# A change to a kernel

A Trainium2 kernel in raw Bass. Each change is traced through the code before it is run; then its result is given, and at the end why.

## The inputs

From the reference program:

~~~python
kernel_name = 'mk_gnn_preln_d4_gnn_r8_22ed6f'
~~~

The reference program's inputs, by name, type and shape:

~~~text
x: float32 [6250, 64]
src: int32 [200000]
dst: int32 [200000]
edge_attr_16: float32 [200000, 16]
edge_attr_8: float32 [200000, 8]
edge_weight: float32 [200000]
L0_gnn_W: float32 [3, 64, 64]
L0_gnn_b: float32 [3, 64]
L1_gnn_W1: float32 [64, 80]
L1_gnn_W2: float32 [64, 64]
L1_gnn_att_l: float32 [64]
L1_gnn_att_r: float32 [64]
L1_gnn_bias: float32 [64]
L1_gnn_ln_gamma: float32 [64]
L1_gnn_ln_beta: float32 [64]
L2_gnn_W1: float32 [136, 64]
L2_gnn_b1: float32 [64]
L2_gnn_W2: float32 [64, 64]
L2_gnn_b2: float32 [64]
L3_gnn_W: float32 [64, 64]
L3_gnn_attn_l: float32 [64]
L3_gnn_attn_r: float32 [64]
L3_gnn_bias: float32 [64]
~~~

## The kernel

This version passes the check below. Parts that the changes do not touch are left out, as marked.

~~~python
import math
from contextlib import ExitStack
import numpy as np
import concourse.bass as bass
from concourse import mybir
F32 = mybir.dt.float32
I32 = mybir.dt.int32
BF16 = mybir.dt.bfloat16
ALU = mybir.AluOpType
ACT = mybir.ActivationFunctionType
AX = mybir.AxisListType
P = 128
N_NODES = 6250
N_EDGES = 200000
D = 64
LAYERS = 3
D16, D8 = 16, 8
T = -(-N_NODES // P)
TP = -(-T // 4) * 4
NB = T + 1
KC = -(-N_EDGES // (P * 32)) * 32
SLAB = 16
GE = 2 * P
BODY = 16
LAG = 8
CA = 4
BODY_A = 8
NGR = KC // 2
NCH = NGR // BODY
NG = -(-(-(-N_EDGES // GE) + T - 1) // BODY) * BODY
PLACED = [2, 3, 5, 9, 15, 15]
ACT_BINS = 28
NS = 2 * 1024
SCHED = 7
SCHED_A = 4
PAY = 32
NO_DST = 8192
W_AT, SRC_AT, DST_AT, E16_AT, E8_AT = 0, 1, 2, 3, 19
ROW = D + 1
NGA = KC // CA
NA = -(-(-(-N_EDGES // (CA * P)) + T - 1) // BODY_A) * BODY_A
ITER_A = NA // BODY_A
RING_A = 8
PEELED_A = 9
RING = 4
COLS = RING * 2 * BODY
# ... lines 47 to 53 stand in the diff
SLOTS = 8
TILES_A_STEP = 4
STEPS_N = TP // 4
PAD_TILES = TP - T
NO_SCORE = -2.0 ** 60
BIG = 2.0 ** 100
START = 2.0 ** 90
# ... lines 61 to 73 stand in the diff
C_MID = C_PAD + PAD_TILES
C_ROW = C_MID + NB
# ... lines 76 to 79 left out
def need(eng, sem, value):
    if isinstance(value, int) and value <= 0:
        return
    eng.wait_ge(sem, value)
class Own:
    def __init__(self, eng, sem):
        self.eng, self.sem, self.n = eng, sem, 0
    def wait(self):
        need(self.eng, self.sem, self.n)
    def count(self, instruction):
        instruction.then_inc(self.sem, 1)
        self.n = self.n + 1
def build(nc, d, out):
    with ExitStack() as ctx:
        def sb(name, shape, dt=F32):
            return ctx.enter_context(nc.sbuf_tensor(name, shape, dt))
# ... lines 96 to 103 stand in the diff
        UZ = area[:, UZ_START:Y_START].rearrange("p (h t c) -> p h t c", h=2, c=D)
# ... lines 105 to 112 stand in the diff
        GA = area[:, G_START:GA_END].rearrange("p (s c) -> p s c", c=ROW)
        GA_groups = area[:, G_START:GA_END].rearrange("p (g s c) -> p g s c", s=CA, c=ROW)
        ACC = sb("ACC", [P, TP, ROW])
        small = {n: sb("n_" + n, [P, TP]) for n in
                 ("arg", "res", "r", "q", "a", "b", "c", "e", "er", "s")}
        args3, res3 = sb("args3", [P, 3, TP]), sb("res3", [P, 3, TP])
        sums_of = ACC[:, :, :].rearrange("p t c -> p (t c)")[:, 0:TP * D].rearrange("p (t c) -> p t c", c=D)
        W = sb("W", [P, 2 * NG])
        DL = sb("DL", [P, 2 * NG])
# ... lines 122 to 127 stand in the diff
        z_flat = Z[:, :, :].rearrange("p t c -> p (t c)")
        pack_at = TP * D - 2 * PIECE * PAY
        pack_buf = [z_flat[:, pack_at + h * PIECE * PAY:pack_at + (h + 1) * PIECE * PAY].rearrange("p (s c) -> p s c", c=PAY)
                    for h in range(2)]
        table_parts = UZ[:, :, :, :].rearrange("p h t c -> p (h t c)").bitcast(BF16)[:, 0:TP * 3 * D].rearrange(
            "p (t k c) -> p t k c", k=3, c=D)
# ... lines 134 to 140 stand in the diff
                                                       ("ends", "starts", "extra", "has", "floors", "first_grp"))
        cum_a = sb("cum_a", [P, NB])
        grp_i = sb("grp_i", [P, 3, NB], I32)
        TI = area[:, 0:NG]
        TIA = sb("TIA", [P, NA])
# ... lines 146 to 154 stand in the diff
        ident, tri = const[:, C_ID:C_ID + P], const[:, C_TRI:C_TRI + P]
        iota, ones = const[:, C_IOTA:C_IOTA + P], const[:, C_ONE:C_ONE + P]
        bins, groups = const[:, C_BIN:C_BIN + NB], const[:, C_GRP:C_GRP + SCHED]
# ... lines 158 to 197 left out
        RES = sb("RES", [P, LAG + NA + BODY_A])
# ... lines 199 to 250 left out
        packed = nc.dram_tensor("packed", (P, NS, PAY), F32).ap()
        e8_items = nc.dram_tensor("e8_items", (P, NG * 2 * D8), F32).ap()
        packed_rows = packed.rearrange("p s c -> (p s) c")
# ... lines 254 to 267 stand in the diff
        sched_made, sched_stored, sched_loaded = sem("sched_made"), sem("sched_stored"), sem("sched_loaded")
        pos_made = sem("pos_made")
# ... lines 270 to 272 left out
        unpacked = sem("unpacked")
# ... lines 274 to 278 left out
        table_made, table_stored = sem("table_made"), sem("table_stored")
# ... lines 280 to 297 left out
        GCN, ATT, MLP = "gcn", "att", "mlp"
# ... lines 299 to 302 left out
        ITEMS_BEFORE = [sum(n_items(m) for m in range(n)) for n in range(PASSES)]
# ... lines 304 to 311 left out
        def steps(eng, body, lag, on_chip=False):
            for u in range(BODY):
                body(u, 0, on_chip)
            if on_chip:
                with nc.Fori(1, NCH, engines=[eng.engine], hint_back_edge=True) as i:
                    body(None, i, True)
            with nc.Fori(NCH if on_chip else 1, ITER, engines=[eng.engine], hint_back_edge=True) as i:
# ... lines 319 to 325 stand in the diff
                for u in range(BODY_A):
                    body(u, first)
            with nc.Fori(2, ITER_A, engines=[eng.engine], hint_back_edge=True) as i:
# ... lines 329 to 331 left out
        class Tiles:
            def __init__(self, words, bits):
                self.words, self.bits = words, bits
            def __getitem__(self, at):
                return self.words[at] >> self.bits
        class Slots:
            def __init__(self, words):
                self.words = words
            def __getitem__(self, at):
                return self.words[at] & 63
        loads = [0]
        def values(eng, what, n, top):
            loads[0] += 1
# ... lines 345 to 352 stand in the diff
            if u % 4 == 2 or (u == 0 and isinstance(i, int)):
                eng.wait_ge(rows_here, (quad[(u + 2) // 4 if u else 0] & 1023) + (ROWS_BEFORE[n] + 1))
        def ds(start, size):
            return slice(start, start + size) if isinstance(start, int) else bass.ds(start, size)
        block = ctx.enter_context(nc.Block())
        @block.sync
        def _(sp):
            sp.dma_start(const[:, :], d["constants"]).then_inc(s_const, 16)
            sp.dma_start(dst_raw, d["dst"]).then_inc(s_dst, 16)
# ... lines 362 to 366 left out
            for h in range(2):
# ... lines 368 to 375 left out
                for k in range(h * D8, P, 2 * D8):
                    small_loads.append((we_f[k:k + D8, h, :], d["w2_1"][2 * D:2 * D + D8, :]))
            sp.wait_ge(cleared, 1)
            for to, what in small_loads:
                sp.dma_start(to, what).then_inc(s_w, 16)
# ... lines 381 to 390 stand in the diff
            sp.wait_ge(pos_made, 1)
            for h in range(2):
                sp.dma_start(slab[:, h, :, :], d["payload"][:, h * SLAB:(h + 1) * SLAB, :]).then_inc(slab_in[h], 16)
                sp.dma_start(slab_pos[:, h, :], pos[:, h * SLAB:(h + 1) * SLAB]).then_inc(slab_in[h], 16)
            for j in range(len(PLACED)):
                sp.wait_ge(pos_made, j + 1)
                with sp.Fori(max(sum(PLACED[:j]), 1), sum(PLACED[:j + 1])) as i:
                    for h in range(2):
                        sp.wait_ge(scattered[h], i * (16 * SLAB))
                        at = i * (2 * SLAB) + h * SLAB
                        sp.dma_start(slab[:, h, :, :], d["payload"][:, bass.ds(at, SLAB), :]).then_inc(slab_in[h], 16)
                        sp.dma_start(slab_pos[:, h, :], pos[:, bass.ds(at, SLAB)]).then_inc(slab_in[h], 16)
# ... lines 403 to 412 stand in the diff
                        end = min(BODY // 2 * (h + 1), fetched(n))
                        for q in range(BODY // 2 * h, end):
                            sp.wait_ge(gathered[LANDS[n]][q], i * 32 + (landed(n) + 32))
                            if PLAN[n][0] != ATT or q % 2 == 1:
                                sp.sem_inc(rows_here, 1)
                        if not last:
                            indices(i + 1, h)
                    for q in range(fetched(n), BODY):
                        if PLAN[n][0] == GCN:
                            sp.wait_ge(taken[q - fetched(n)], i + (n * NCH + 1))
                        else:
                            sp.wait_ge(taken_e, i + 1)
                        sp.sem_inc(rows_here, 1)
# ... lines 426 to 430 left out
            sp.wait_ge(out_made, 1)
            full = N_NODES // P
            sp.dma_start(out[0:full * P, :].rearrange("(t p) c -> p t c", p=P), X[:, 0:full, :]).then_inc(out_stored, 16)
            sp.dma_start(out[full * P:N_NODES, :], X[0:N_NODES - full * P, full, :]).then_inc(out_stored, 16)
            sp.wait_ge(out_stored, 32)
        @block.gpsimd
        def _(pool):
# ... lines 438 to 445 left out
            for n, (kind, kb) in enumerate(PLAN):
                used, before_n, each, late = {GCN: (agg_ready, ITEMS_BEFORE[n], 1, 0), ATT: (zr_ready, kb, 1, 0),
                                              MLP: (h_done, kb, 3, 2)}[kind]
                pool.wait_ge(table_stored, 16 * (n + 1))
                def gathers(i, slot):
                    for h in range(2):
                        pool.wait_ge(idx_ready[h], i * 16 + 16 * (n * NCH + 1))
# ... lines 453 to 476 left out
        def _(v):
# ... lines 478 to 491 left out
            def reduce64(to, what):
                own.wait()
                own.count(v.tensor_reduce(to, what, AX.X, ALU.add))
            def tt(to, a, b, op):
                own.wait()
                own.count(v.tensor_tensor(to, a, b, op))
# ... lines 498 to 509 left out
                own.count(v.memset(w, 0.0))
            own.wait()
# ... lines 512 to 519 stand in the diff
            v.wait_ge(s_dst, 16)
            own.count(v.tensor_scalar(pos_hi, dst_raw, 7, None, ALU.logical_shift_right))
            own.wait()
            v.tensor_scalar(bucket, pos_hi, float(T), None, ALU.min).then_inc(bucket_made, 1)
            v.wait_ge(bucket_made, 1)
            low = NB - ACT_BINS
            at0 = own.n
# ... lines 527 to 562 left out
            def item_words(ks, cum_of, bits, top, to):
                n_j = ks.shape[-1]
                by_tile = [P, n_j, T]
                before = before_flat[:, 0:n_j * T].rearrange("p (j t) -> p j t", t=T)
                f0, f1 = sched_f[:, 0, 0:n_j], sched_f[:, 1, 0:n_j]
                tt(before, cum_of[:, 0:T].unsqueeze(1).to_broadcast(by_tile), ks.unsqueeze(2).to_broadcast(by_tile), ALU.is_le)
                reduce64(f0, before)
                tt(before, before, extra[:, 0:T].unsqueeze(1).to_broadcast(by_tile), ALU.mult)
                reduce64(f1, before)
                tt(f1, ks, f1, ALU.subtract)
                ts(f1, f1, float(top), None, ALU.min)
                own.wait()
                own.count(v.scalar_tensor_tensor(to, f0, float(1 << bits), f1, ALU.mult, ALU.add))
# ... lines 576 to 590 stand in the diff
                c0, c1 = c1, c1 + units * 2 * SLAB
                here = slice(c0, c1)
                ps_mask, ps_scan = bank[3][:, 0:c1 - c0], bank[4][:, 0:c1 - c0]
                at0 = own.n
                with v.Fori(0, NB) as b:
# ... lines 596 to 619 left out
            at0 = own.n
            first, items_a = RES[:, LAG:LAG + NA], gid[:, 0:NA]
# ... lines 622 to 654 left out
            v.tensor_copy(ve[:, :], ps_x[1][:, 8:8 + D16]).then_inc(unpacked, 1)
            v.wait_ge(unpacked, 1)
# ... lines 657 to 691 left out
            def product_starts():
                own.wait()
                v.tensor_copy(small["res"][:, 0:1], small["r"][:, 0:1]).then_inc(mm_src, 1)
# ... lines 695 to 716 left out
            def run_pass(n):
# ... lines 718 to 727 left out
                def one_hot(g, u, q):
                    need(v, agg_ready, g + (gb - 7))
                    v.tensor_tensor(OHB[:, q, :, :], iota_b[:, :].unsqueeze(1).to_broadcast([P, 2, P]),
                                    DLw[:, 2 * u:2 * u + 2].unsqueeze(2).to_broadcast([P, 2, P]),
                                    ALU.is_equal).then_inc(oh_ready, 1)
# ... lines 733 to 743 stand in the diff
                    if u == 0:
                        v.wait_ge(code_ready, i + (n * (NCH + 1) + 1))
                    for tile in range(u * TILES_A_STEP, min((u + 1) * TILES_A_STEP, T)):
                        need(v, tile_used, j + max(tile - SLOTS + 1, 0))
                        v.tensor_scalar(tile_hot(tile), code, float(tile), None, ALU.is_equal).then_inc(tile_ready, 1)
                def take_rows(i):
                    v.wait_ge(tile_used, i * T + (n * NCH * T + T))
# ... lines 751 to 757 left out
                def choose_e(i):
                    need(v, code_spread_e, i)
                    at = i * (2 * BODY) + (2 * BODY - ON_CHIP_E)
                    move(chosen_e, SRC[:, ds(at, ON_CHIP_E)]).then_inc(chosen_ready_e, 1)
                def tile_hots_e(i, u):
# ... lines 763 to 765 left out
                    for tile in here:
                        need(v, tile_used_e, i * T + max(tile - RING_E + 1, 0))
                        v.tensor_scalar(tile_hot_e(tile), code_e, float(tile), None, ALU.is_equal).then_inc(tile_ready_e, 1)
# ... lines 769 to 774 left out
                def hidden(g, r, col):
# ... lines 776 to 778 left out
                    v.tensor_tensor(H[:, r, :, :], ps_e[r % 2][:, 0:2 * D].rearrange("p (s c) -> p s c", s=2),
                                    G_groups[:, bass.ds(col, 1), :, 0:D].rearrange("p a s c -> p (a s) c"), ALU.add).then_inc(h_done, 1)
# ... lines 781 to 797 left out
                def add_up(g, r, t):
# ... lines 799 to 805 left out
                    v.tensor_tensor(acc, acc, ps_a[r % 2][:, 0:ROW], ALU.add).then_inc(acc_done, 1)
                lag = {GCN: 1, MLP: 7}[kind]
                def step(u, i, t, cols, quad, on_chip):
# ... lines 809 to 813 left out
                    if kind == MLP:
                        first = hidden(g - 4, (u - 4) % 4, cols[u - 4 + LAG]) if live(4) else iter(())
# ... lines 816 to 831 left out
                        if on_chip and u == 13:
                            take_rows_e(i)
                        return
                    if on_chip:
                        tile_hots(i, u)
# ... lines 837 to 843 stand in the diff
                        add_up(g - lag, (u - lag) % 8, t[u - lag + LAG])
                def split_attributes(i):
                    need(v, el_ready, i * BODY + eb)
                    v.wait_ge(e8_in, i * 16 + 16)
                    raw = EB[:, :, :]
                    three = [P, BODY, 3, 2 * D8]
                    first, second, last = E8P[:, :, 0:6:2, :], E8P[:, :, 1:6:2, :], E8P[:, :, 6:8, :]
                    e0 = i * 4 + 1
                    v.tensor_copy(first, raw.unsqueeze(2).to_broadcast(three)).then_inc(split_done, 1)
# ... lines 853 to 855 left out
                    v.tensor_copy(second, e8_rest[:, :, :].unsqueeze(2).to_broadcast(three)).then_inc(split_done, 1)
# ... lines 857 to 861 left out
                def windows(i):
# ... lines 863 to 866 left out
                    if not last:
                        if kind == MLP:
                            split_attributes(i)
                        move(DLw[:, :], DL[:, bass.ds(i * (2 * BODY), 2 * BODY)]).then_inc(win_done, 1)
                    v.wait_ge(win_done, i + (WINDOWS[n] + (0 if last else 1)))
                def body(u, i, on_chip):
# ... lines 873 to 886 stand in the diff
                if n > 0:
                    if n != 1:
                        steps(v, body, lag, on_chip=True)
                        v.wait_ge(acc_done, gb + NG)
# ... lines 891 to 895 left out
                    at0 = own.n
                    for lo, hi, on_chip in ((1, NCH, True), (NCH, ITER, False)):
# ... lines 898 to 901 left out
                        at0 = at0 + UNPACK_A_OPS[0] * (hi - lo)
                        own.n = at0
                    for u in range(lag):
                        body(u, ITER, False)
                    v.wait_ge(acc_done, gb + NG)
                    v.wait_ge(unpacked, 2 * (ITER + ITER_A) + 1)
# ... lines 908 to 929 stand in the diff
                slope = SLOPES[n]
                sr = small_ring
                own_score = EAV if n == 3 else MASK
                def own_scores(g, u, r, words):
                    need(v, v_ready, g * 2 + (2 * kb - 14))
                    if u % 4 == 0:
                        v.wait_ge(rows_here, (words[u + 3 + LAG] & 511) + (ROWS_BEFORE[n] + 1))
                    scores = GA_groups[:, bass.ds(words[u + LAG] & 63, 1), :, D].rearrange("p a s -> p (a s)")
                    v.tensor_tensor(EL[:, r, :], scores, own_score[:, ds(g * CA, CA)], ALU.add).then_inc(el_ready, 1)
# ... lines 939 to 947 left out
                def node_score(g, r, t):
                    need(v, of_edge, g + (kb - 7))
                    move(pair[:, r, 0:1], small["er"][:, bass.ds(t, 1)]).then_inc(b_done, 1)
# ... lines 951 to 959 left out
                def shift(g, r, u):
                    last, first = pair[:, (r - 1) % 8, 1:2], RESw[:, u + LAG:u + LAG + 1]
# ... lines 962 to 980 left out
                def weigh(g, r, slot):
                    v.wait_ge(p_ready, g + (kb + 1))
                    got = GA_groups[:, bass.ds(slot, 1), :, 0:D].rearrange("p a s c -> p (a s) c")
                    v.tensor_tensor(ZR_A[:, r % 2, :, 0:D], got,
                                    ZR_A[:, r % 2, :, D].unsqueeze(2).to_broadcast([P, CA, D]), ALU.mult).then_inc(zr_ready, 1)
# ... lines 986 to 992 left out
                def windows(i):
                    last = isinstance(i, int) and i == ITER_A
                    need(v, oh_ready, i * BODY_A + gb)
                    if not last:
                        move(DLw[:, :], DLA[:, ds(i * (CA * BODY_A), CA * BODY_A)]).then_inc(win_done, 1)
                    need(v, shift_ready, i * BODY_A + (kb - 2) if not isinstance(i, int) or i > 0 else kb)
                    move(RESw[:, :], RES[:, ds(i * BODY_A, BODY_A + LAG)]).then_inc(win_done, 1)
# ... lines 1000 to 1024 left out
                def body(u, i):
                    for u in range(BODY_A) if u is None else [u]:
                        if u == 0:
                            windows(i)
                            body.words = values(v, sched_a[0:1, ds(i * BODY_A, BODY_A + LAG)], BODY_A + LAG, T * 512 + 511)
                        step(u, i, body.words)
                clear_sums()
                steps_a(v, body, 5)
                v.wait_ge(acc_done, gb + NA)
                v.wait_ge(rows_here, ROWS_BEFORE[n + 1])
            def three_parts(parts, what, rest):
                own.wait()
                own.count(v.tensor_copy(parts[0], what))
                tt(rest, what, parts[0], ALU.subtract)
                own.wait()
# ... lines 1040 to 1046 stand in the diff
            layer_input()
            q_, r_, a_, b_, c_, e_, s_ = (nodes(small[k]) for k in ("q", "r", "a", "b", "c", "e", "s"))
# ... lines 1049 to 1112 left out
            reduce64(args3[:, 2, :], Z[:, :, :])
            own.wait()
            ask(v.tensor_scalar(nodes(A), args3[:, 2, :], 1e-30, None, ALU.max))
            own.count(v.tensor_copy(a_, nodes(R)))
# ... lines 1117 to 1123 stand in the diff
                    buf = pack_buf[h]
                    half = BODY // 2
                    v.wait_ge(pack_in[h], j * (16 * half) + 16 * half)
                    v.wait_ge(unpacked, j * 2 + (h + 1))
                    at = ds((j * 2 + h) * PIECE, PIECE)
# ... lines 1129 to 1144 stand in the diff
                for h in range(2):
                    buf = pack_buf[h]
                    half = BODY_A // 2
                    v.wait_ge(pack_in[h], j * (16 * half) + (16 * half + 8 * BODY * ITER))
                    v.wait_ge(unpacked, j * 2 + (2 * ITER + h + 1))
                    at = ds((j * 2 + h) * PIECE, PIECE)
                    tile_of = TIA[:, ds((j * 2 + h) * half, half)].unsqueeze(2).to_broadcast([P, half, CA])
# ... lines 1152 to 1154 left out
                    local = DLA[:, at].rearrange("p (g s) -> p g s", s=CA)
                    own.count(v.scalar_tensor_tensor(local, tile_of, -float(P), local, ALU.mult, ALU.add))
                    reduce64(EAV[:, at], prod16[:, :, :])
                    own.count(v.tensor_scalar(MASK[:, at], DLA[:, at], 0.0, None, ALU.is_lt))
                    stt(MASK[:, at], DLA[:, at], float(P - 1), MASK[:, at], ALU.is_gt, ALU.add)
                    ts(MASK[:, at], MASK[:, at], NO_SCORE, None, ALU.mult)
                    own.wait()
                    v.tensor_tensor(EAV[:, at], EAV[:, at], MASK[:, at], ALU.add).then_inc(unpacked, 1)
# ... lines 1163 to 1170 stand in the diff
            for layer in range(LAYERS):
                if layer:
                    product_ends()
                    reduce64(args3[:, 2, :], U[:, :, :])
# ... lines 1175 to 1179 left out
                    tt(r_, res3[:, 1, :], s_, ALU.mult)
                    own.count(v.tensor_copy(a_, res3[:, 2, :]))
# ... lines 1182 to 1193 stand in the diff
                tt(Z[:, :, :], sums_of, sums_of, ALU.mult)
                reduce64(args3[:, 0, :], Z[:, :, :])
                if layer + 1 < LAYERS:
                    stt(Z[:, :, :], sums_of, 0.0, sums_of, ALU.max, ALU.mult)
# ... lines 1198 to 1225 left out
            def attention(n):
# ... lines 1227 to 1232 left out
                v.memset(Y[:, T:TP, D:ROW], NO_SCORE).then_inc(table_made, 1)
# ... lines 1234 to 1250 left out
            v.tensor_copy(small["c"][:, 0:1], small["r"][:, 0:1]).then_inc(table_made, 1)
# ... lines 1252 to 1268 left out
        def _(a):
# ... lines 1270 to 1335 left out
                def body(u, i):
                    for u in range(BODY_A) if u is None else [u]:
                        if not isinstance(i, int) or 0 <= BODY_A * i + u - 1 < NA:
                            matrices(i * BODY_A + (u - 1), (u - 1) % 4, (u - 1) % 8)
                        if not isinstance(i, int) or 0 <= BODY_A * i + u - 3 < NA:
                            weights(i * BODY_A + (u - 3), (u - 3) % 8)
                steps_a(a, body, 3)
            def mlp_pass(n):
# ... lines 1344 to 1366 left out
                def load_e8(i):
                    need(a, split_done, i * 4)
                    a.dma_start(EB[:, :, :].rearrange("p g c -> p (g c)"),
                                e8_items[:, ds(i * (BODY * 2 * D8), BODY * 2 * D8)]).then_inc(e8_in, 16)
                def body(u, i, on_chip, last=False):
                    if u is None or u == 0:
                        body.quad = quads_of(a, i)
                    for u in range(BODY) if u is None else [u]:
                        if not isinstance(i, int) or 0 <= BODY * i + u - 1 < NG:
                            if u > 0:
                                need_rows(a, n, body.quad, u - 1, i)
                            transposed(i * BODY + (u - 1), (u - 1) % 8)
                        if u == 1 and not last:
                            load_e8(i + 1)
                        if on_chip:
                            if u < BODY - 1:
                                tiles(i, u + 1)
                            if u == BODY - 2:
                                codes(i + 1)
                            if u == BODY - 1:
                                tiles(i + 1, 0)
                a.wait_ge(quads_made, 1)
                for h in range(2):
                    a.wait_ge(e8_out[h], 16 * ITER)
# ... lines 1391 to 1402 left out
            def code_made(n, i):
                a.wait_ge(code_spread, i + (n * (NCH + 1) + 1))
                need(a, tile_ready, i * T + n * NCH * T)
                a.activation(code, ps_code[:, 0:ON_CHIP * P], ACT.Identity, bias=own_row).then_inc(code_ready, 1)
# ... lines 1407 to 1410 left out
            def second_pass():
                half = BODY_A // 2
                def fetch(j):
                    group = values(a, sched_a[0:1, ds(j * BODY_A + LAG, BODY_A)], BODY_A, T * 512 + 511)
                    for h in range(2):
                        a.wait_ge(unpacked, j * 2 + (2 * ITER + h))
                        for k in range(half):
                            a.dma_start(pack_buf[h][:, CA * k:CA * k + CA, :],
                                        packed_groups_a[:, bass.ds(group[h * half + k] & 511, 1), :, :].rearrange(
                                            "p a s c -> p (a s) c")).then_inc(pack_in[h], 16)
                a.wait_ge(table_made, 2)
# ... lines 1422 to 1426 left out
                with a.Fori(1, NCH) as i:
                    fetch(i + 4)
                    code_made(1, i + 1)
                for j in range(NCH + 4, ITER_A):
                    fetch(j)
# ... lines 1432 to 1438 stand in the diff
                        for k in range(half):
                            a.dma_start(pack_buf[h][:, 2 * k:2 * k + 2, :],
                                        packed_groups[:, bass.ds(group[h * half + k] & 1023, 1), :, :].rearrange("p a s c -> p (a s) c")).then_inc(pack_in[h], 16)
                def store_e8(j):
                    for h in range(2):
                        a.wait_ge(pack_in[h], j * (16 * half) + 16 * half)
# ... lines 1445 to 1486 stand in the diff
                b = NB - ACT_BINS - 1 + j
                need(a, signs_summed, j - 1)
# ... lines 1489 to 1494 left out
            for layer in range(LAYERS):
# ... lines 1496 to 1508 left out
                else:
                    a.wait_ge(sched_loaded, 32)
# ... lines 1511 to 1522 left out
        def _(pe):
# ... lines 1524 to 1557 left out
            def gcn_pass(n):
                def spread(i):
                    pe.wait_ge(chosen_ready, i + (n * (NCH + 1) + 1))
# ... lines 1561 to 1565 left out
                def rows_from_table(i, u):
# ... lines 1567 to 1569 left out
                    for tile in range(u * TILES_A_STEP, min((u + 1) * TILES_A_STEP, T)):
                        pe.wait_ge(tile_ready, i * T + (n * NCH * T + tile + 1))
                        for c in range(ON_CHIP):
                            o = pe.matmul(ps_rows[c // 2][:, c % 2 * 3 * D:(c % 2 + 1) * 3 * D],
                                          tile_hot(tile)[:, c * P:(c + 1) * P],
                                          table_parts[:, tile, :, :].rearrange("p k c -> p (k c)"),
                                          start=tile == 0 and c % 2 == 0, stop=tile == T - 1 and c % 2 == 1)
                        o.then_inc(tile_used, 1)
# ... lines 1578 to 1584 stand in the diff
                            rows_from_table(i, u)
                        if on_chip and u == 13:
                            spread(i + 1)
                        pe.wait_ge(oh_ready, g + (ITEMS_BEFORE[n] + 1))
                        sums(g, u % 8, u % 2, n, [G_groups[:, bass.ds(body.cols[u], 1), c, 0:D].rearrange("p a c -> p (a c)")
                                                  for c in range(2)], D)
                steps(pe, body, 0, on_chip=True)
# ... lines 1592 to 1603 stand in the diff
                pe.wait_ge(oh_ready, g + (ITEMS_BEFORE[n] + 1))
# ... lines 1605 to 1636 left out
                def body(u, i):
                    for u in range(BODY_A) if u is None else [u]:
                        def live(back):
                            return not isinstance(i, int) or 0 <= BODY_A * i + u - back < NA
                        g = i * BODY_A + u
                        if live(1):
                            transposes_a(g - 1, (u - 1) % 4, (u - 1) % 8)
                        if live(4):
                            sums_a(g - 4, (u - 4) % 4, (u - 4) % 8)
                        if live(1):
                            matrix(g - 1, (u - 1) % 8)
                        if live(2):
                            to_edges(g - 2, (u - 2) % 8)
# ... lines 1650 to 1710 left out
            pe.wait_ge(sched_loaded, 32)
# ... lines 1712 to 1777 left out
~~~

## The check

Each version is built for the chip and then run in the instruction-level simulator with its race detector on. The run must end, and the outputs must be finite and agree with the reference within bounds. A version can fail by a data race, a semaphore race, a deadlock, NaN or inf, wrong values, a read of memory that it has not written, or a refusal by the build. The simulator fills memory that was never written with NaN and refuses most reads of bytes that still belong to an earlier tile.

## Change 1, to the kernel above

~~~diff
--- before.py
+++ after.py
@@ -47,7 +47,7 @@
 ITER = NG // BODY
 PASSES = 6
 PIECE = BODY
-AHEAD = 5
+AHEAD = 2
 ON_CHIP = 4
 ON_CHIP_E = 2
 RING_E = 7
@@ -61,13 +61,13 @@
 MAX_NORM = 1.0 - 0.004
 ATANH_MAX = math.atanh(MAX_NORM)
 LN_EPS = 1e-5
-assert 7 * KC <= CA * NA + 2 * NG + BODY * 2 * D8 + COLS * ROW and RING_A * 2 * BODY * ROW <= COLS * ROW + 2 * TP * D + TP * ROW
+assert RING_A * 2 * BODY * ROW <= COLS * ROW + 2 * TP * D + TP * ROW
 assert STEPS_N % 2 == 1 and KC % (2 * BODY) == 0 and NCH % RING == 1
 assert NCH * BODY_A == NGA and (NCH - PEELED_A) % RING_A == 0 and NA - NGA <= RING_A * BODY_A - 2 * BODY_A
 assert P * SCHED_A >= NA + BODY_A and NGA < 512 and ITER_A == NCH + 6
 assert NG - NGR <= RING * BODY - BODY and NG - NGR >= T - 1
 assert max(PLACED) * 2 * SLAB <= 512 and sum(PLACED) * 2 * SLAB == KC and KC % (2 * SLAB) == 0
-assert NS * P >= N_EDGES and P * SCHED >= NG + BODY and P * SCHED >= NGR + 2 * BODY
+assert NS * P >= N_EDGES and P * SCHED >= NG + BODY and NCH == ITER - 3
 C_ID, C_TRI, C_IOTA, C_ONE, C_BIN, C_GRP = 0, P, 2 * P, 3 * P, 4 * P, 4 * P + NB
 C_GRP_A = C_GRP + SCHED
 C_PAD = C_GRP_A + SCHED_A
@@ -96,8 +96,9 @@
         def sem(name):
             return ctx.enter_context(nc.semaphore(name))
         X = sb("X", [P, TP, D])
-        MASK_END, SRCI_END = CA * NA, CA * NA + 2 * NG
-        G_START = SRCI_END + BODY * 2 * D8
+        MASK_END = CA * NA
+        EB_END = MASK_END + BODY * 2 * D8
+        G_START = max(EB_END, 7 * KC - COLS * ROW)
         UZ_START = G_START + COLS * ROW
         Y_START = UZ_START + 2 * TP * D
         area = sb("area", [P, Y_START + TP * ROW])
@@ -105,8 +106,7 @@
         U, Z = UZ[:, 0, :, :], UZ[:, 1, :, :]
         Y = area[:, Y_START:].rearrange("p (t c) -> p t c", c=ROW)
         MASK = area[:, 0:MASK_END]
-        SRCI = area[:, MASK_END:SRCI_END].bitcast(I32)
-        EB = area[:, SRCI_END:G_START].rearrange("p (g c) -> p g c", c=2 * D8)
+        EB = area[:, MASK_END:EB_END].rearrange("p (g c) -> p g c", c=2 * D8)
         G = area[:, G_START:UZ_START].rearrange("p (s c) -> p s c", c=ROW)
         G_groups = area[:, G_START:UZ_START].rearrange("p (g s c) -> p g s c", s=2, c=ROW)
         GA_END = G_START + RING_A * 2 * BODY * ROW
@@ -122,6 +122,7 @@
         SRC = sb("SRC", [P, KC + 2 * BODY], I32)
         EAV = sb("EAV", [P, CA * NA])
         DLA = sb("DLA", [P, CA * NA])
+        group_rows = DLA[:, 0:2 * BODY * PAY].rearrange("p (s c) -> p s c", c=PAY)
         bucket, mask, signs, rank, dst_raw, pos, pos_hi = (area[:, i * KC:(i + 1) * KC] for i in range(7))
         signs = signs.bitcast(BF16).rearrange("p (h c) -> p h c", h=2)
         dst_raw, pos, pos_hi = (w.bitcast(I32) for w in (dst_raw, pos, pos_hi))
@@ -134,7 +135,7 @@
         y_flat = Y[:, :, :].rearrange("p t c -> p (t c)")
         slab = y_flat[:, 0:2 * SLAB * PAY].rearrange("p (h s c) -> p h s c", h=2, c=PAY)
         slab_pos = sb("slab_pos", [P, 2, SLAB], I32)
-        itmp = sb("itmp", [P, 2, PIECE], I32)
+        itmp = sb("itmp", [P, 2, 2 * BODY], I32)
         prod16 = sb("prod16", [P, PIECE, D16])
         cnt, base, tot, grp, cum = (sb(n, [P, NB]) for n in ("cnt", "base", "tot", "grp", "cum"))
         ends, starts, extra, has, floors, first_grp = (sb(n, [P, NB]) for n in
@@ -146,9 +147,9 @@
         sums = sb("sums", [P, NB])
         before_flat = U[:, :, :].rearrange("p t c -> p (t c)")
         sched_f = sb("sched_f", [P, 2, SCHED])
-        sched_i = sb("sched_i", [P, 2, SCHED], I32)
+        sched_i = sb("sched_i", [P, SCHED], I32)
         sched_ai = sb("sched_ai", [P, SCHED_A], I32)
-        sched = sb("sched", [1, 2, P * SCHED + LAG], I32)
+        sched = sb("sched", [1, P * SCHED + LAG], I32)
         sched_a = sb("sched_a", [1, P * SCHED_A + LAG], I32)
         quads = sb("quads", [1, P * SCHED // 4], I32)
         const = sb("const", [P, C_ALL])
@@ -254,14 +255,14 @@
         packed_groups = packed.rearrange("p (g s) c -> p g s c", s=2)
         packed_groups_a = packed.rearrange("p (g s) c -> p g s c", s=CA)
         table = nc.dram_tensor("table", (P * TP, ROW), F32).ap()
-        sched_d = nc.dram_tensor("sched_d", (2 * P * SCHED,), I32).ap()
+        sched_d = nc.dram_tensor("sched_d", (P * SCHED,), I32).ap()
         sched_ad = nc.dram_tensor("sched_ad", (P * SCHED_A,), I32).ap()
         s_const, s_w, s_x, s_dst = sem("s_const"), sem("s_w"), sem("s_x"), sem("s_dst")
         first_rows = sem("first_rows")
         s_gid, win_done = sem("s_gid"), sem("win_done")
         cleared, quads_made = sem("cleared"), sem("quads_made")
         e8_out = [sem("e8_out0"), sem("e8_out1")]
-        e8_in, src_in, rows_here = sem("e8_in"), sem("src_in"), sem("rows_here")
+        e8_in, group_in, src_made, rows_here = sem("e8_in"), sem("group_in"), sem("src_made"), sem("rows_here")
         dve_done = sem("dve_done")
         counted, prefixes = sem("counted"), sem("prefixes")
         bucket_made, signs_summed = sem("bucket_made"), sem("signs_summed")
@@ -319,7 +320,6 @@
                 body(None, i, False)
             for u in range(lag):
                 body(u, ITER, False)
-        WORD_OF, FIRST_OF = range(2)
         TOP = T * 1024 + 1023
         def steps_a(eng, body, lag):
             for first in range(2):
@@ -345,8 +345,8 @@
             regs = [eng.alloc_register(f"v{loads[0]}_{j}") for j in range(n)]
             eng.load(regs, what)
             return [eng.snap(r, donate=True, min_val=0, max_val=top) for r in regs]
-        def items_of(eng, row, i, back, top):
-            return values(eng, sched[0:1, row, ds(i * BODY + (LAG - back), BODY + back)], BODY + back, top)
+        def items_of(eng, i, back, top):
+            return values(eng, sched[0:1, ds(i * BODY + (LAG - back), BODY + back)], BODY + back, top)
         def quads_of(eng, i):
             return values(eng, quads[0:1, ds(i * (BODY // 4), BODY // 4 + 1)], BODY // 4 + 1, NGR - 1)
         def need_rows(eng, n, quad, u, i):
@@ -381,10 +381,9 @@
             sp.dma_start(gid, d["group_ids"]).then_inc(s_gid, 16)
             sp.dma_start(X[:, 0:T, :], d["x"]).then_inc(s_x, 16)
             sp.wait_ge(sched_made, 2)
-            sp.dma_start(sched_d.rearrange("(r p j) -> p r j", p=P, j=SCHED), sched_i[:, :, :]).then_inc(sched_stored, 16)
+            sp.dma_start(sched_d.rearrange("(p j) -> p j", p=P), sched_i[:, :]).then_inc(sched_stored, 16)
             sp.wait_ge(sched_stored, 16)
-            sp.dma_start(sched[0:1, :, LAG:LAG + P * SCHED],
-                         sched_d.rearrange("(a r n) -> a r n", a=1, r=2)).then_inc(sched_loaded, 16)
+            sp.dma_start(sched[0:1, LAG:LAG + P * SCHED], sched_d.rearrange("(a n) -> a n", a=1)).then_inc(sched_loaded, 16)
             sp.dma_start(sched_ad.rearrange("(p j) -> p j", p=P), sched_ai[:, :]).then_inc(sched_stored, 16)
             sp.wait_ge(sched_stored, 32)
             sp.dma_start(sched_a[0:1, LAG:LAG + P * SCHED_A], sched_ad.rearrange("(a n) -> a n", a=1)).then_inc(sched_loaded, 16)
@@ -403,10 +402,10 @@
             for n in range(PASSES):
                 sp.wait_ge(table_made, n + 1)
                 sp.dma_start(table.rearrange("(p t) c -> p (t c)", p=P),
-                             Y[:, :, :].rearrange("p t c -> p (t c)")).then_inc(table_stored, 16)
+                             (Y if n else ACC)[:, :, :].rearrange("p t c -> p (t c)")).then_inc(table_stored, 16)
                 def indices(i, h):
                     if n == 0:
-                        sp.wait_ge(src_in, i * (16 * BODY) + 16 * BODY)
+                        sp.wait_ge(src_made, i + 1)
                     sp.dma_start(idx[:, h, :], SRC[:, ds(i * (2 * BODY) + BODY * h, BODY)]).then_inc(idx_ready[h], 16)
                 def rows_of(i, last):
                     for h in range(2):
@@ -512,8 +511,9 @@
             v.memset(we_f, 0.0).then_inc(cleared, 1)
             v.wait_ge(s_const, 16)
             own.count(v.memset(X[:, T:TP, :], 0.0))
-            own.count(v.memset(sched[:, :, :], 0))
+            own.count(v.memset(sched[:, :], 0))
             own.count(v.memset(sched_a[:, :], 0))
+            own.count(v.memset(SRC[:, KC:], 0))
             own.count(v.memset(rank, 0.0))
             own.count(v.tensor_copy(iota_b[:, :], iota))
             own.count(v.tensor_copy(ident_b[:, :], ident))
@@ -576,15 +576,9 @@
             item_counts(9, cum_a)
             item_words(groups_a, cum_a, 9, NGA - 1, sched_ai[:, :])
             item_counts(8, cum)
-            item_words(groups, cum, 10, NGR - 1, sched_i[:, WORD_OF, :])
-            by_tile = [P, SCHED, T]
-            before = before_flat[:, 0:SCHED * T].rearrange("p (j t) -> p j t", t=T)
-            tt(before, floors[:, 0:T].unsqueeze(1).to_broadcast(by_tile), groups.unsqueeze(2).to_broadcast(by_tile), ALU.is_lt)
-            tt(before, before, extra[:, 0:T].unsqueeze(1).to_broadcast(by_tile), ALU.mult)
-            reduce64(sched_f[:, 0, :], before)
-            tt(sched_f[:, 0, :], groups, sched_f[:, 0, :], ALU.add)
-            own.wait()
-            v.tensor_scalar(sched_i[:, FIRST_OF, :], sched_f[:, 0, :], float(NG - 1), 2.0, ALU.min, ALU.mult).then_inc(sched_made, 1)
+            item_words(groups, cum, 10, NGR - 1, sched_i[:, :])
+            own.wait()
+            v.tensor_copy(grp[:, 0:1], floors[:, 0:1]).then_inc(sched_made, 1)
             v.memset(itmp[:, :, :], 0).then_inc(sched_made, 1)
             c1 = 0
             for units in PLACED:
@@ -733,11 +727,11 @@
                 def attributes(g, u, r):
                     need(v, mt_ready, g + (eb - 7))
                     move(E8S[:, r, :], e8_flat[:, u, :]).then_inc(el_ready, 1)
-                def choose(i):
+                def choose(i, made=None):
                     need(v, code_spread, i + n * (NCH + 1))
                     at = i * (2 * BODY) + (2 * BODY - ON_CHIP)
                     if n == 0:
-                        v.wait_ge(src_in, i * (16 * BODY) + 16 * BODY)
+                        v.wait_ge(src_made, made)
                     move(chosen[:, :], SRC[:, ds(at, ON_CHIP)]).then_inc(chosen_ready, 1)
                 def tile_hots(i, u):
                     j = i * T + n * NCH * T
@@ -837,7 +831,7 @@
                     if live(0):
                         weighted_one_hot(g, u, i, u % 8, quad)
                     if on_chip and u == 10:
-                        choose(i + 1)
+                        choose(i + 1, body.made(i))
                     if on_chip and u == 13:
                         take_rows(i)
                     if live(lag):
@@ -873,14 +867,15 @@
                     for u in range(BODY) if u is None else [u]:
                         if u == 0:
                             windows(i)
-                            words = items_of(v, WORD_OF, i, LAG, TOP)
+                            words = items_of(v, i, LAG, TOP)
                             body.t, body.cols = Tiles(words, 10), Slots(words)
                             if kind != MLP:
                                 body.quad = quads_of(v, i)
                         step(u, i, body.t, body.cols, body.quad, on_chip)
                 body.quad = None
+                body.made = lambda i: i + 2
                 if kind == GCN:
-                    choose(0)
+                    choose(0, 1)
                 if kind == MLP:
                     choose_e(0)
                 clear_sums()
@@ -908,22 +903,33 @@
                     own.wait()
                     return
                 unpack(AHEAD)
+                sources(AHEAD)
                 for u in range(BODY):
                     body(u, 0, True)
+                ops = UNPACK_OPS + SOURCE_OPS
                 at0 = own.n
-                with v.Fori(1, ITER - AHEAD) as i:
-                    own.n = (i - 1) * UNPACK_OPS + at0
+                with v.Fori(1, NCH - AHEAD) as i:
+                    own.n = (i - 1) * ops + at0
                     unpack(i + AHEAD)
+                    sources(i + AHEAD)
                     body(None, i, True)
-                own.n = at0 + UNPACK_OPS * (ITER - AHEAD - 1)
-                with v.Fori(ITER - AHEAD, NCH) as i:
-                    body(None, i, True)
-                with v.Fori(NCH, ITER) as i:
+                at0 = at0 + ops * (NCH - AHEAD - 1)
+                body.made = lambda i: NCH
+                for lo, hi, on_chip in ((NCH - AHEAD, NCH, True), (NCH, ITER - AHEAD, False)):
+                    with v.Fori(lo, hi) as i:
+                        own.n = (i - lo) * UNPACK_OPS + at0
+                        unpack(i + AHEAD)
+                        body(None, i, on_chip)
+                    at0 = at0 + UNPACK_OPS * (hi - lo)
+                own.n = at0
+                with v.Fori(ITER - AHEAD, ITER) as i:
                     body(None, i, False)
                 for u in range(lag):
                     body(u, ITER, False)
                 v.wait_ge(acc_done, gb + NG)
                 v.wait_ge(unpacked, 2 * ITER + 1)
+                for h in range(2):
+                    v.wait_ge(e8_out[h], 16 * ITER)
                 own.wait()
             def att_pass(n):
                 kb, gb, eb = PLAN[n][1], ITEMS_BEFORE[n], SHARED[n]
@@ -1040,7 +1046,7 @@
                 own.count(v.tensor_copy(parts[1], rest))
                 tt(parts[2], rest, parts[1], ALU.subtract)
             v.wait_ge(sched_loaded, 32)
-            words_of = sched[0:1, WORD_OF, LAG:LAG + P * SCHED].rearrange("a (n f) -> a n f", f=4)
+            words_of = sched[0:1, LAG:LAG + P * SCHED].rearrange("a (n f) -> a n f", f=4)
             v.tensor_scalar(quads[0:1, :], words_of[:, :, 1], 1023, None, ALU.bitwise_and).then_inc(quads_made, 1)
             v.wait_ge(quads_made, 1)
             v.wait_ge(s_x, 16)
@@ -1117,7 +1123,10 @@
             layer_factors(0, args3[:, 2, :])
             own.count(layer_rows(0, ACC[:, :, 0:D]))
             own.wait()
+            own.count(v.memset(ACC[:, :, D:ROW], 0.0))
+            own.wait()
             v.tensor_copy(small["e"][:, :], small["r"][:, :]).then_inc(first_rows, 1)
+            v.tensor_copy(small["c"][:, :], small["r"][:, :]).then_inc(table_made, 1)
             own.wait()
             def unpack(j):
                 for h in range(2):
@@ -1129,16 +1138,18 @@
                     tile_of = TI[:, ds((j * 2 + h) * half, half)].unsqueeze(2).to_broadcast([P, half, 2])
                     own.count(move(W[:, at], buf[:, :, W_AT]))
                     own.count(move(DL[:, at], buf[:, :, DST_AT].bitcast(I32)))
+                    local = DL[:, at].rearrange("p (g s) -> p g s", s=2)
                     own.wait()
-                    local = DL[:, at].rearrange("p (g s) -> p g s", s=2)
-                    own.count(v.scalar_tensor_tensor(local, tile_of, -float(P), local, ALU.mult, ALU.add))
-                    own.count(v.tensor_scalar(itmp[:, 1, :], buf[:, :, SRC_AT].bitcast(I32), 7, None,
-                                              ALU.logical_shift_right))
-                    own.count(v.tensor_scalar(itmp[:, 0, :], buf[:, :, SRC_AT].bitcast(I32), P - 1, None,
-                                              ALU.bitwise_and))
-                    own.wait()
-                    v.scalar_tensor_tensor(SRCI[:, at], itmp[:, 0, :], float(TP), itmp[:, 1, :],
-                                           ALU.mult, ALU.add).then_inc(unpacked, 1)
+                    v.scalar_tensor_tensor(local, tile_of, -float(P), local, ALU.mult, ALU.add).then_inc(unpacked, 1)
+            def sources(j):
+                v.wait_ge(group_in, j * 16 + 16)
+                need(v, src_made, j)
+                words = group_rows[:, :, SRC_AT].bitcast(I32)
+                own.count(v.tensor_scalar(itmp[:, 0, :], words, P - 1, None, ALU.bitwise_and))
+                own.count(v.tensor_scalar(itmp[:, 1, :], words, 7, None, ALU.logical_shift_right))
+                own.wait()
+                v.scalar_tensor_tensor(SRC[:, ds(j * (2 * BODY), 2 * BODY)], itmp[:, 0, :], float(TP), itmp[:, 1, :],
+                                       ALU.mult, ALU.add).then_inc(src_made, 1)
             UNPACK_A_OPS = [0]
             def unpack_a(j):
                 at_start = own.n
@@ -1163,8 +1174,10 @@
                 if not UNPACK_A_OPS[0]:
                     UNPACK_A_OPS[0] = own.n - at_start
             counted_0 = own.n
+            sources(0)
+            SOURCE_OPS = own.n - counted_0
             unpack(0)
-            UNPACK_OPS = own.n - counted_0
+            UNPACK_OPS = own.n - counted_0 - SOURCE_OPS
             v.wait_ge(unpacked, 3)
             own.wait()
             own.count(v.memset(Y[:, :, D:ROW], 0.0))
@@ -1182,12 +1195,15 @@
                     layer_factors(layer, args3[:, 2, :])
                     layer_rows(layer, Y[:, :, 0:D]).then_inc(table_made, 1)
                 else:
-                    own.wait()
-                    v.tensor_copy(Y[:, :, 0:D], ACC[:, :, 0:D]).then_inc(table_made, 1)
                     for j in range(1, AHEAD):
+                        sources(j)
                         unpack(j)
                 v.wait_ge(table_made, layer + 1)
-                three_parts([table_parts[:, :, k, :] for k in range(3)], Y[:, :, 0:D], sums_of)
+                if layer:
+                    three_parts([table_parts[:, :, k, :] for k in range(3)], Y[:, :, 0:D], sums_of)
+                else:
+                    three_parts([table_parts[:, :, k, :] for k in range(3)], ACC[:, :, 0:D], Y[:, :, 0:D])
+                    v.wait_ge(table_stored, 16)
                 run_pass(layer)
                 if layer + 1 < LAYERS:
                     product_starts()
@@ -1432,7 +1448,7 @@
             def first_pass():
                 half = BODY // 2
                 def fetch(j):
-                    group = items_of(a, WORD_OF, j, 0, TOP)
+                    group = items_of(a, j, 0, TOP)
                     for h in range(2):
                         need(a, unpacked, j * 2 + h)
                         need(a, e8_out[h], j * 16)
@@ -1445,42 +1461,32 @@
                         at = ds((j * 2 + h) * (half * 2 * D8), half * 2 * D8)
                         a.dma_start(e8_items[:, at].rearrange("p (s c) -> p s c", c=D8),
                                     pack_buf[h][:, :, E8_AT:E8_AT + D8]).then_inc(e8_out[h], 16)
-                def to_groups(i):
-                    first = items_of(a, FIRST_OF, i, 0, 2 * NG - 2)
-                    need(a, src_in, i * (16 * BODY))
-                    for q in range(BODY):
-                        a.dma_start(SRC[:, ds(i * (2 * BODY) + 2 * q, 2)],
-                                    SRCI[:, bass.ds(first[q], 2)]).then_inc(src_in, 16)
+                def fetch_groups(j):
+                    need(a, src_made, j)
+                    a.dma_start(group_rows, packed[:, ds(j * (2 * BODY), 2 * BODY), :]).then_inc(group_in, 16)
                 for h in range(2):
                     a.wait_ge(scattered[h], KC // (2 * SLAB) * 16 * SLAB)
+                fetch_groups(0)
                 a.wait_ge(first_rows, 1)
                 fetch(0)
                 for j in range(AHEAD + 1):
+                    fetch_groups(j + 1) if j < AHEAD else None
                     store_e8(j)
                     if j < AHEAD:
                         fetch(j + 1)
-                    if j == RING - 1:
-                        to_groups(0)
-                a.wait_ge(unpacked, 2 * AHEAD + 1)
-                to_groups(1)
                 code_made(0, 0)
-                def each(i, fetching):
+                def each(i, sources):
                     a.wait_ge(unpacked, (i + AHEAD) * 2 + 3)
-                    if fetching:
-                        fetch(i + AHEAD + 1)
-                    to_groups(i + 2)
+                    if sources:
+                        fetch_groups(i + AHEAD + 1)
+                    fetch(i + AHEAD + 1)
                     code_made(0, i + 1)
-                    if fetching:
-                        store_e8(i + AHEAD + 1)
+                    store_e8(i + AHEAD + 1)
                 each(0, True)
-                with a.Fori(1, ITER - AHEAD - 1) as i:
+                with a.Fori(1, NCH - AHEAD - 1) as i:
                     each(i, True)
-                each(ITER - AHEAD - 1, False)
-                for i in range(ITER - AHEAD, NCH):
-                    to_groups_now = i + 2 <= NCH
-                    if to_groups_now:
-                        to_groups(i + 2)
-                    code_made(0, i + 1)
+                with a.Fori(NCH - AHEAD - 1, NCH) as i:
+                    each(i, False)
             a.wait_ge(s_const, 16)
             a.wait_ge(bucket_made, 1)
             for j in range(ACT_BINS + 1):
@@ -1578,7 +1584,7 @@
                 spread(0)
                 def body(u, i, on_chip):
                     if u is None or u == 0:
-                        body.cols = Slots(items_of(pe, WORD_OF, i, 0, TOP))
+                        body.cols = Slots(items_of(pe, i, 0, TOP))
                     for u in range(BODY) if u is None else [u]:
                         g = i * BODY + u
                         if on_chip:
@@ -1592,12 +1598,12 @@
             def with_tiles(step):
                 def body(u, i, on_chip):
                     if u is None:
-                        t = Tiles(items_of(pe, WORD_OF, i, LAG, TOP), 10)
+                        t = Tiles(items_of(pe, i, LAG, TOP), 10)
                         for u in range(BODY):
                             step(u, i, t, on_chip)
                     else:
                         if u == 0:
-                            body.t = Tiles(items_of(pe, WORD_OF, i, LAG, TOP), 10)
+                            body.t = Tiles(items_of(pe, i, LAG, TOP), 10)
                         step(u, i, body.t, on_chip)
                 return body
             def transposes(g, q, r, n):
~~~

### Trace

1. The diff, hunk by hunk.
- AHEAD goes 5→2. The space and NCH asserts change.
- `area` loses SRCI. EB moves to MASK_END, and `G_START = max(EB_END, 7*KC - COLS*ROW)`.
- `group_rows` is a view of DLA, and `itmp` grows to 32 columns.
- `sched`, `sched_i` and `sched_d` lose their row dimension.
- Semaphores: `src_in` is replaced by `group_in` and `src_made`.
- SP: schedule DMAs in the new shape, first table stored from ACC, `indices` waits on `src_made`.
- Vector: memset of SRC's tail, new `sched_made` carrier, `choose` takes a count, pass 0 loops rebuilt, `e8_out` waits added, early `table_made`, `unpack` split into `unpack` and `sources`, `three_parts` on ACC with rest in Y.
- Scalar: `to_groups` is replaced by `fetch_groups`, loops rebuilt.
- PE: `items_of` loses an argument.

2. Constants: T=49, TP=52, KC=1568, NGR=784, NCH=49, NG=832, ITER=52, NA=440, ITER_A=55. The new assert `NCH == ITER - 3` is 49==49, and 896≥848 holds. The other changed assert needs 16640 ≤ 8320+6656+3380=18356, which holds.

3. Layout. MASK is 0..1760 and EB 1760..2016. G_START=max(2016, 10976-8320=2656)=2656, and UZ_START=10976. The seven setup arrays need 7*1568=10976, so they end exactly where U begins. Does `before_flat` in U clobber `pos_hi`? No, `pos_hi` is 9408..10976. GA ends at 2656+16640=19296 and Y starts at 17632, an overlap of 1664 columns; before it was 20320-18656=1664. `area` shrinks by 1024 columns (4 KiB per partition), and `itmp` adds 128 bytes.

4. Do SRC contents stay right? Group g owns slots 2g and 2g+1 of each partition (`packed_groups`). `fetch_groups(j)` reads slots 32j..32j+31, and `sources(j)` writes SRC columns 32j..32j+31. Value: (src & 127)*52 + (src>>7), matching table row p*TP+t and exact in fp32. Last j=48 covers slots to 1567. Were groups 782 and 783 written? 200704 payload rows are scattered over 784*256=200704 places, so both were. Old chunk 49 is now `v.memset(SRC[:, KC:], 0)`, so `choose(49)` reads written zeros.

5. `group_rows` handshake. `fetch_groups(j)` needs `src_made >= j`. `sources(j)` waits `group_in >= 16j+16`, needs `src_made >= j`, does two reads, `own.wait()`, then increments `src_made`. One DMA is in flight at most, so the count of 16 is unambiguous (the Trainium skill's DMA page wants that for a shared semaphore). `itmp` reuse is closed by `need(v, src_made, j)`. The words are int32 views of SBUF, a legal Vector operand. `unpack_a` writes DLA only from pass 1, after all 49 chunks were read.

6. Startup on Scalar. `fetch_groups(0)`, then first_rows, then `fetch(0)`. j=0: `fetch_groups(1)` needs src_made 1, from `sources(0)`, which Vector runs right after first_rows. Then store 0, `fetch(1)`. j=1: `fetch_groups(2)` needs 2; Vector's `range(1, 2)` runs `sources(1)`, whose DMA is already out. `fetch(2)` needs unpacked 4 and 5; `unpack(1)` brings it to 5. j=2: store 2. Then `code_made(0, 0)` waits for `choose(0, 1)`, which Vector reaches after `table_stored`.

7. Does Vector hang at `v.wait_ge(table_stored, 16)`? SP stores when table_made is 1, raised before `sources(0)`. SP's scatter loads depend on scatters and `pos_made`, not on this wait. It gets through.

8. Middle. `each(0)`: unpacked 7 comes from `unpack(2)` in run_pass. `fetch_groups(3)` needs 3, met by `sources(2)`, whose DMA left at j=1. `fetch(3)` precedes `code_made(0, 1)`. Vector trip 1: `unpack(3)`, `sources(3)`, both already fetched. Trip i needs fetches i+2, issued in `each(i-1)` before its code wait. Could `each(i-1)` start too late? Its predecessor's `code_made(0, i-1)` needs only trip i-2's tiles and spread. No cycle forms. `choose(i+1)` waits i+2 while src_made is i+3. SP's `indices(i+1)` wants i+2, likewise met.

9. Tail. Vector loop (1,47): sources up to 48, unpack up to 48. Loop (47,49): unpack 49, 50. Loop (49,50): unpack 51. Then (50,52) with nothing. Scalar: `fetch_groups` to 45+3=48 in Fori(1,46), and `each(46..48, False)` fetches 49..51. `each(48)` waits unpacked 103 = 1+2*51, met by `unpack(50)` in trip 48. `body.made` = 49 at trips 47 and 48, met after `sources(48)` in trip 46. The count of code_made calls is still 50. SP's loop bounds in `rows_of` are left out, but the pool's `16 * (n * NCH + 1)` gives 49 index loads per half per pass, so no wait for 50 arises.

10. Own counts. The first loop has 46 trips of `ops`, and `at0 + ops * (NCH - AHEAD - 1)` is 46. The next two loops add 2 and 1 trips of UNPACK_OPS. `UNPACK_OPS = own.n - counted_0 - SOURCE_OPS` with sources measured first: 2 and 4. These agree.

11. pack_buf reuse with AHEAD 2. `fetch(j)` needs unpacked 2j+h and e8_out 16j; both halves of j-1 are complete by then. e8_out reaches 16*52, so the new waits after the pass are met, and they guard Z before Vector rewrites it.

12. ACC as the first table. `own.count(layer_rows(0, ...))`, wait, memset of column D, wait, then the `table_made` increment: the DMA reads finished bytes. `clear_sums()` comes only after `table_stored` 16. `three_parts` writes its rest into Y; `slab` sits in Y, but its scatters ended before Scalar's `fetch(0)`, which `unpack(0)` waited for. table_parts takes U plus 1664 columns of Z; pack_buf begins at Z column 2304.

13. The `sched_made` carrier writes `grp[:, 0:1]`, and the table signal overwrites `small["c"]`. sched_i is finished by the preceding `own.wait()`. Any later readers of `grp` and of the old `c` are in left-out lines, as is any early use of DLA; no printed line reads them stale. `small["c"]` is followed by `v.wait_ge(table_made, 1)`.

14. Shapes. `sched[0:1, ds(...)]` is 2-D like `sched_a`. `words_of[:, :, 1]` is [1,224], equal to `quads`. `body.made` is set before any call.

15. No printed place fails. The riskiest new access is the `group_rows` DMA over bytes Vector reads, closed by `need(a, src_made, j)` and `v.wait_ge(group_in, j * 16 + 16)`. What remains is hidden use of `grp`, `c` or DLA. A pass is expected.

Verdict before the run: it passes the check (chance of passing: 80 in 100).

### Result

The version passed the check.

## Why change 1 passed

A near version failed with a data race:

~~~text
RaceCondition: Single-core race (core 0)
WRITE(area) without proper synchronization with prior op READ(area) that updates e8_out0 to 832, but this WRITE only waited on e8_out0 >= 816. The prior op is SDMA packets on HWDGE queue of Activation (qActDynamicHW) engines 0,1,2,3,4,5,6,7,8,9,10,11,12,13,14,15 (#983 on engine 0).
[cut]
~~~

From that version to this one:

~~~diff
--- before.py
+++ after.py
@@ -929,4 +929,6 @@
                 v.wait_ge(acc_done, gb + NG)
                 v.wait_ge(unpacked, 2 * ITER + 1)
+                for h in range(2):
+                    v.wait_ge(e8_out[h], 16 * ITER)
                 own.wait()
             def att_pass(n):
~~~

The weakest place is the end of pass 0. `pack_buf` is a view of Z inside `area`, and `store_e8` reads it by DMA on the Activation queue. `fetch(51)` waits for `e8_out` only up to 51*16 = 816. The last read, `store_e8(51)`, brings each count to 52*16 = 832. `unpacked` shows that Vector has read the buffer, not that this DMA has.

The near version lacks only the two `e8_out` lines. Its message names exactly this gap: a WRITE of `area` that waited on `e8_out0 >= 816` against a READ that updates it to 832. The writer is not named; likely it is Vector's later write over Z. `v.wait_ge(e8_out[h], 16 * ITER)` waits for 832 on both halves before `run_pass` ends.

Before the change, `to_groups` DMAs followed `store_e8(51)` on the same queue, and `src_in` was waited on. Likely that covered the read: the Trainium skill's DMA page says that, in one engine's queue, a later completed descriptor implies that an earlier one has finished reading. Now `store_e8(51)` in `each(48, False)` is the last printed DMA of `first_pass`. The deciding rule, from the message and that DMA page, is that overwriting a DMA's source from another engine needs a wait that proves the read has finished; with no later DMA of the pass on its queue to wait on, that is its full completion count.

On a chip. No chip run of this version is shown, and a pass in the simulator leaves that open.

The trace in hindsight. Step 11 decided it: it gives the final count 16*52 and says the new waits "guard Z before Vector rewrites it". The near version's 816 against 832 confirms that. Step 15 ranks the `group_rows` DMA as the riskiest access, while the near run broke at the last `store_e8`; step 11 had not asked what protected that read before. Steps 9 and 13 lean on left-out lines: the loop bounds in `rows_of`, and other readers of `grp`, `small["c"]` and DLA. The pass settles those doubts for the simulator only.

To carry over. When a change removes later DMAs from a queue or moves a store to the loop's end, check that the last read of a reused buffer is waited for at its full final count before another engine overwrites it.
